# A change to a kernel

A Trainium2 kernel in raw Bass for eight cores. Each change is traced through the code before it is run; then its result is given, and at the end why.

## The inputs

From the reference program:

~~~python
kernel_name = 'mk_seq_preln_d1_jaxref_1024_330d30'
def setup_inputs(seed: int = 0):
    np.random.seed(seed)
    _w = jnp.asarray
    def _L0_attn_setup():
        import jax, jax.numpy as jnp
        import numpy as np
        KEY_DIM = 64
        key = jax.random.key(seed)
        ks = jax.random.split(key, 5)
        B, N, D, H, K, V = (2, 2048, 1024, 16, 64, 64)
        scale = 0.02
        return {'x': jax.random.normal(ks[0], (B, N, D), dtype=jnp.float32), 'query_proj': jax.random.normal(ks[1], (H, K, D), dtype=jnp.float32) * scale, 'key_proj': jax.random.normal(ks[2], (D, K), dtype=jnp.float32) * scale, 'value_proj': jax.random.normal(ks[3], (D, V), dtype=jnp.float32) * scale, 'output_proj': jax.random.normal(ks[4], (D, H, V), dtype=jnp.float32) * scale}
    _L0_attn_in = _L0_attn_setup()
    def _L0_ffn_setup():
        import jax, jax.numpy as jnp
        import numpy as np
        D_MODEL = 1024
        M = 64
        INNER = 16
        key = jax.random.key(seed)
        ks = jax.random.split(key, 9)
        def init(k, shape, fan_in):
            bound = 1.0 / np.sqrt(fan_in)
            return jax.random.uniform(k, shape, jnp.float32, -bound, bound)
        x = jax.random.normal(ks[0], (16, 4096, D_MODEL), dtype=jnp.float32)
        Win = init(ks[1], (D_MODEL, M), D_MODEL)
        bin_ = init(ks[2], (M,), D_MODEL)
        W1 = init(ks[3], (M, INNER), 1)
        b1 = init(ks[4], (M, INNER), 1)
        W2 = init(ks[5], (M, INNER), INNER)
        b2 = init(ks[6], (M,), INNER)
        Wout = init(ks[7], (M, D_MODEL), M)
        bout = init(ks[8], (D_MODEL,), M)
        return {'x': x, 'Win': Win, 'bin_': bin_, 'W1': W1, 'b1': b1, 'W2': W2, 'b2': b2, 'Wout': Wout, 'bout': bout}
    _L0_ffn_in = _L0_ffn_setup()
    _d = {
        "L0_attn_x": _L0_attn_in["x"],
        "L0_attn_query_proj": _L0_attn_in["query_proj"],
        "L0_attn_key_proj": _L0_attn_in["key_proj"],
        "L0_attn_value_proj": _L0_attn_in["value_proj"],
        "L0_attn_output_proj": _L0_attn_in["output_proj"],
        "L0_ffn_Win": _L0_ffn_in["Win"],
        "L0_ffn_bin_": _L0_ffn_in["bin_"],
        "L0_ffn_W1": _L0_ffn_in["W1"],
        "L0_ffn_b1": _L0_ffn_in["b1"],
        "L0_ffn_W2": _L0_ffn_in["W2"],
        "L0_ffn_b2": _L0_ffn_in["b2"],
        "L0_ffn_Wout": _L0_ffn_in["Wout"],
        "L0_ffn_bout": _L0_ffn_in["bout"],
    }
    _x0 = _d["L0_attn_x"]
    _d["L0_attn_x"] = jax.random.normal(jax.random.fold_in(jax.random.key(seed), 1), (4, 4096, 1024), dtype=_x0.dtype)
    del _x0
    return _d
~~~

## The kernel

This version passes the check below. Parts that the changes do not touch are left out, as marked.

~~~python
import contextlib
import math
import numpy as np
import ml_dtypes
import concourse.bass as bass
import concourse.mybir as mybir
from concourse.bass_utils import run_bass_kernel_spmd
from concourse.alu_op_type import AluOpType as ALU
F32 = mybir.dt.float32
BF16 = mybir.dt.bfloat16
AF = mybir.ActivationFunctionType
D = 1024
DCH = 8
NOWN = 2048
NFULL = 4096
NHP = 8
NK = 4
NTW = 512
NTILES = 32
NSLAB = 8
OTILES = 16
EPS = 1e-5
NPT = 8
SEGS = [(0, hp, 4 * sl, 4 * sl + 4) for sl in range(2) for hp in range(4)]
# ... lines 25 to 31 stand in the diff
OFF_NO = {t: j for j, t in enumerate(OFF_TILES)}
SEG_AT = [0]
for _c in CHUNKS:
    SEG_AT.append(SEG_AT[-1] + len(_c))
NG = SEG_AT[-1]
SEG_OF = [s for s in range(len(SEGS)) for _ in CHUNKS[s]]
NE = 6
# ... lines 39 to 44 left out
def last_part(s):
    return SEGS[s][3] == 32
def queries_of(s):
    k, i, a, b = SEGS[s]
    return [("Q", k, c) for c in ([i] if k < LAST else [2 * (i % 4), 2 * (i % 4) + 1])]
def pv_at(s, r):
    d = 1 if SEGS[s][0] == 0 else 2
    if r < d:
        return []
    if r < 3 * d:
        return list(range(3 * (r - d), 3 * (r - d) + 3))
    return [2 * r, 2 * r + 1]
def phase_a_order():
    def slab(s):
        return [("tr", i, 0) for i in range(4 * s, 4 * s + 4)] + [("K", s, 0)]
# ... lines 60 to 67 stand in the diff
QUERIES_IN = [[], [], [], [], [0, 1, 2], [3], [4, 5], [6, 7]]
def output_parts(b):
    op = [[("op", 4 * b + t, h) for h in range(2)] for t in range(4)]
    fo = [("fo", 4 * b + t, h) for t in range(4) for h in range(2)]
    return op + [[], [("s2", b, 0)], fo[0:4], fo[4:8]]
def later_order():
    o = []
    for p in range(24):
# ... lines 76 to 87 left out
        at = SEG_AT[len(SEGS) - 24 + p]
        o += [(at + 26 * n // len(uses), u) for n, u in enumerate(uses)]
    return o + [(NG, ("ot", LAST, NHP - 1))]
USES = phase_a_order()
USE_NO = {u: n for n, u in enumerate(USES)}
def needs(u):
    kind, a, b = u
    if kind == "Q":
        return [("onr", 8 * (a - 2) + b + 1 if a >= 2 else 0)]
    if kind == "E":
        return [("sev", max(USE_NO.get(q, 1 << 20) for q in queries_of(OFF_TILES[a][0])) + 1)]
    if kind == "ot":
        return [("onr", 8 * a + b + 1)]
    if kind in ("op", "oq"):
        return [("otd", heads_of(a) + 1)]
    if kind == "s2":
        return [("trd", NTILES + GROUPS[a][-1] + 1)]
    if kind == "fo":
        return [("g2c", GROUP_OF[a] + 1)]
    return []
# ... lines 108 to 111 left out
def heads_moved(n):
    k = 8 * LAST
    return 16 * (n // 2 + 1) if n < k else 16 * (k // 2) + 32 * ((n - k) // 2 + 1)
class Dry:
# ... lines 116 to 157 stand in the diff
            else:
                return None
# ... lines 160 to 248 stand in the diff
    x_oth = nc.dram_tensor("x_oth", [NOWN, D], F32, kind="ExternalInput").ap()
    wq_d = nc.dram_tensor("wq", [NHP, 128, DCH * 128], F32, kind="ExternalInput").ap()
    wk_d = nc.dram_tensor("wk", [128, DCH * 64], F32, kind="ExternalInput").ap()
# ... lines 252 to 255 left out
    w1p_d = nc.dram_tensor("w1p", [128, 8], F32, kind="ExternalInput").ap()
    b1p_d = nc.dram_tensor("b1p", [128, 8], F32, kind="ExternalInput").ap()
    w2p_d = nc.dram_tensor("w2p", [128, 8], F32, kind="ExternalInput").ap()
    bin2_d = nc.dram_tensor("bin2", [128, 1], F32, kind="ExternalInput").ap()
# ... lines 260 to 269 left out
    with st:
# ... lines 271 to 279 left out
        wkb = sbuf("wkb", [128, DCH, 128], BF16)
# ... lines 281 to 286 left out
        w1p = sbuf("w1p_s", [128, 8], F32)
        b1p = sbuf("b1p_s", [128, 8], F32)
        b1adj = sbuf("b1adj", [128, 8], F32)
        w2p = sbuf("w2p_s", [128, 8], F32)
        bin2 = sbuf("bin2_s", [128, 1], F32)
# ... lines 292 to 301 left out
        ot = sbuf("ot", [128, 2, NHP, NTW], BF16)
# ... lines 303 to 305 left out
        oacc = sbuf("oacc", [128, NHP, 2, 260], F32)
        zrec = sbuf("zrec", [128, 2, 2, 4, 1], F32)
        on = sbuf("on", [128, 2, 4, 128], BF16)
# ... lines 309 to 325 left out
        osum = obk[:, :].rearrange("p (h x) -> p h x", h=2)[:, :, 0:260]
        idl = sem("ident_load")
        small = sem("small_loads")
# ... lines 329 to 331 left out
        wkl, wvl, wpl, winl, woutl = (sem(n + "_load") for n in ("wk", "wv", "wp", "win", "wout"))
# ... lines 333 to 340 left out
        b1s = sem("b1adj_set")
        bns = sem("bn_stats")
        agg = sem("ln_aggr")
        nrm = sem("normed")
        sev = sem("side_evac")
        oev = sem("o_evac")
        rcp = sem("z_recip")
        onr = sem("o_normed")
        ffn = sem("ffn_op")
        gac = sem("g_accum")
        g2c = sem("g2_cast")
        pol = sem("poly_step")
        exv = sem("exped_by_dve")
# ... lines 354 to 367 left out
        smd = sem("side_mm")
        wkd = sem("wk_doubled")
# ... lines 370 to 376 left out
        pvd = sem("pv_mm")
        epv = sem("off_pv_mm")
        trl = [sem(f"tile_transposed{q}") for q in range(4)]
        otl = [sem(f"heads_transposed{q}") for q in range(2)]
# ... lines 381 to 389 left out
        def wait_ev(e, n):
            if n >= 0:
                e.wait_ge(sev, n + 1)
# ... lines 393 to 399 left out
        def pe_side(te, note, choose=None):
            for n in range(len(USES) + (2 * len(OFF_TILES) + len(later_order()) if choose else 0)):
                while n == len(USES) and choose() is None:
                    yield "later"
                kind, a, b = USES[n]
# ... lines 405 to 417 stand in the diff
                    parts = [(0, 3), (3, 4)] if a == 1 else [(0, 4)]
                    for t0, t1 in parts:
                        tr = USE_NO["tr", 4 * a + t1 - 1, 0]
# ... lines 421 to 465 stand in the diff
                    for c in range(4):
                        r = te.transpose(view[:, c * 128:(c + 1) * 128], on[:, b % 2, c, :], identb[:])
                elif kind in ("op", "oq"):
# ... lines 469 to 475 stand in the diff
                    te.wait_ge(otl[done % 2], heads_moved(done))
# ... lines 477 to 488 stand in the diff
                    for t in GROUPS[a]:
# ... lines 490 to 502 stand in the diff
                    te.wait_ge(g2c, gi + 1)
                    r = te.matmul(bank[:], g2b[:, t * 128:(t + 1) * 128],
                                  woutb[:, b * 512:(b + 1) * 512], start=True, stop=True)
                r.then_inc(smd, 1)
                note("smd", n + 1)
        def pv_half(te, s, h):
            k, hp, a, b = SEGS[s]
# ... lines 510 to 528 left out
        def ln_stats_a(v, li):
            q = li % 4
            wait_x(v, li)
            v.bn_stats(lnst[:, q, 0:6], xt(li)[:, 0:512])
        def ln_stats_b(v, li):
            q = li % 4
            v.bn_stats(lnst[:, q, 6:12], xt(li)[:, 512:1024]).then_inc(bns, 1)
            v.wait_ge(bns, li + 1)
            v.bn_aggr(lnmv[:, q, :], lnst[:, q, :]).then_inc(agg, 1)
        def ln_stats(v, li):
            ln_stats_a(v, li)
            ln_stats_b(v, li)
        def ln_norm(v, li):
            q = li % 4
            v.wait_ge(rsd, li + 1)
            if 4 <= li < 8:
                v.wait_ge(ptr, li - 3)
            elif li < NTILES + 4:
                if li >= 8:
                    v.wait_ge(smd, USE_NO["tr", li - 4, 0] + 1)
            else:
                v.wait_ge(trl[q], 16 * ((li - NTILES) // 4))
# ... lines 551 to 584 stand in the diff
                        v.wait_ge(onr, 8)
                    elif b == 0 and a >= 2:
                        v.wait_ge(exv, a - 1)
                    v.tensor_scalar(ez_i[a % 2][:, b * 512:(b + 1) * 512], bank[:],
                                    (127 - POLY_SHIFT) * 2.0 ** 23, 0.0, op0=ALU.add,
                                    op1=ALU.max).then_inc(sev, 1)
                elif kind == "tr":
                    v.tensor_copy(r1t[:, slab_buf(a // 4), :, (a % 4) * 128:(a % 4 + 1) * 128],
                                  bank[:, :].bitcast(BF16).rearrange("p (j t) -> p j t", t=128)
                                  ).then_inc(sev, 1)
# ... lines 595 to 613 left out
                elif kind == "s2":
                    w = 128 * len(GROUPS[a])
                    v.wait_ge(g2c, a)
                    v.tensor_copy(s2sb[:, 0:w], bank[:, 0:w]).then_inc(sev, 1)
                else:
                    t = a % 4
                    xh = xbuf[:, t, b * 512:(b + 1) * 512]
                    v.tensor_tensor(xh, xh, bank[:], op=ALU.add).then_inc(sev, 1)
                    note("sev", n + 1)
                    yield [], 75
                    v.wait_ge(sev, n + 1)
                    if a == 0 and b == 0:
# ... lines 626 to 656 stand in the diff
                    if p:
                        yield [], 75
                        v.wait_ge(ffn, f + 2 * p + 2)
                    if p == 1:
                        v.scalar_tensor_tensor(ga, hr[0][:, 0:w], b2h[:], hh, op0=ALU.add,
                                               op1=ALU.add).then_inc(gac, 1)
                    elif 1 < p < 7:
                        v.wait_ge(gac, 6 * a + p - 1)
                        v.tensor_tensor(ga, gb, hh, op=ALU.add).then_inc(gac, 1)
                    elif p == 7:
                        v.wait_ge(gac, 6 * a + 6)
                        v.tensor_tensor(g2b[:, 0:w], gb, hh, op=ALU.add).then_inc(g2c, 1)
                note("g2c", a + 1)
# ... lines 670 to 676 stand in the diff
                                op1=ALU.bitwise_or).then_inc(pol, 1)
                yield [], 75
                v.tensor_scalar(z_i, z_i, -0x800000, None, op0=ALU.bitwise_and).then_inc(pol, 1)
                yield [], 117
                v.wait_ge(pol, 5 * j + 1)
                v.scalar_tensor_tensor(eu, em, POLY[0], em, op0=ALU.add, op1=ALU.mult).then_inc(pol, 1)
                yield [], 117
                v.scalar_tensor_tensor(ew, em, POLY[2], em, op0=ALU.add, op1=ALU.mult).then_inc(pol, 1)
                yield [], 130
                v.wait_ge(pol, 5 * j + 4)
                v.scalar_tensor_tensor(ew, ew, POLY[3], z, op0=ALU.add, op1=ALU.mult).then_inc(pol, 1)
                yield [("epv", j - NE + 1)], 132
                v.wait_ge(pol, 5 * j + 5)
                if j >= NE:
                    v.wait_ge(epv, j - NE + 1)
# ... lines 692 to 699 stand in the diff
        block = st.enter_context(nc.Block())
        @block.tensor
        def _(te):
            gen = pe_side(te, lambda *a: None)
            next(gen)
            te.wait_ge(idl, 16)
            for step in range(5):
                if step < 4:
                    te.wait_ge(nrm, step + 1)
                    if step >= 2:
                        te.wait_ge(pta, step - 1)
# ... lines 711 to 729 left out
                if i == 0:
                    te.wait_ge(wkd, 1)
                if i >= 2:
                    te.wait_ge(kev, i - 1)
                for j in range(DCH):
                    r = te.matmul(kbank[i % 2], wkb[:, j, :], r1t[:, 0, j, i * 128:(i + 1) * 128],
# ... lines 736 to 742 stand in the diff
                if g + 2 < NG:
                    s = SEG_OF[g + 2]
                    k, hp, a, b = SEGS[s]
                    r = g + 2 - SEG_AT[s]
                    if r == 0 and s > 0:
                        wait_ev(te, max(USE_NO.get(q, -1) for q in queries_of(s)))
                    if s == 0:
                        te.wait_ge(kev, min(r + 2, 4))
                    elif k == 0 and hp == 0 and (a + r) % 4 == 0:
                        wait_ev(te, USE_NO["K", (a + r) // 4, 0])
                    if g >= 0:
                        te.wait_ge(ex, g + 1)
                    mc = CHUNKS[s][r]
                    for hh in range(2):
                        mm = te.matmul(sps[g % 2][:, hh * 512:(hh + 1) * 512],
                                       k2t[64 * hh:64 * hh + 64, mc * 128:(mc + 1) * 128],
                                       queries(k, hp, hh), start=True, stop=True)
# ... lines 760 to 766 stand in the diff
                    for h in pv_at(s, g - SEG_AT[s]):
                        if h == 0 and s > 0:
                            before = SEGS[s - 1]
                            if before[0] == 0:
                                te.wait_ge(oev, s)
                            else:
                                te.wait_ge(onr, 8 * before[0] + before[1] + 1)
                        if k == 0 and hp == 0 and h % 8 == 0:
                            wait_ev(te, USE_NO["V", (a + h // 2) // 4, 0])
# ... lines 776 to 782 stand in the diff
                for h in range(2):
                    for c in (NHP - 2, NHP - 1):
                        r = te.matmul(sps[t % 2][:, h * 512:(h + 1) * 512],
                                      ot[:, LAST % 2, c, t % 4 * 128:(t % 4 + 1) * 128],
# ... lines 787 to 806 left out
            te.wait_ge(g2c, len(GROUPS))
            for t in GROUPS[-1]:
                for h in range(2):
# ... lines 810 to 846 stand in the diff
                          side[1][:, :].bitcast(BF16).rearrange("p (j t) -> p j t", t=128)).then_inc(ptv, 1)
            v.wait_ge(qmm, 1)
# ... lines 849 to 873 stand in the diff
                v.tensor_tensor(xbuf[:, t % 4, :], xbuf[:, t % 4, :], sps[t % 2][:], op=ALU.add).then_inc(xad, 1)
                v.wait_ge(xad, n + 1)
                ln_stats(v, li)
                ln_norm(v, li)
# ... lines 878 to 880 left out
            for p in range(8):
                v.wait_ge(rel, p + 1)
                dst = g2b[:, 256:512] if p == 7 else gacc[p % 2][:, 0:256]
                if p == 0:
                    v.tensor_scalar(dst, zt[p % 4], w2p[:, p:p + 1], b2h[:], op0=ALU.mult,
                                    op1=ALU.add).then_inc(gtl, 1)
                else:
                    v.wait_ge(gtl, p)
                    v.scalar_tensor_tensor(dst, zt[p % 4], w2p[:, p:p + 1], gacc[(p + 1) % 2][:, 0:256],
                                           op0=ALU.mult, op1=ALU.add).then_inc(g2c if p == 7 else gtl, 1)
            for t in GROUPS[-1]:
                for h in range(2):
                    v.wait_ge(fot, 2 * (t - GROUPS[-1][0]) + h + 1)
                    xh = xbuf[:, t % 4, h * 512:(h + 1) * 512]
                    v.tensor_tensor(xh, xh, sps[t % 2][:, h * 512:(h + 1) * 512], op=ALU.add).then_inc(oad, 1)
        @block.scalar
# ... lines 897 to 910 stand in the diff
                    sc.activation(k2t[:, i * 128:(i + 1) * 128], kbank[i % 2], AF.Copy,
                                  scale=SCORE_SCALE).then_inc(kev, 1)
            for g in range(NG):
                sc.wait_ge(smm, g + 1)
                sc.activation(ptu[:, g % NPT, :], sps[g % 2][:], AF.Exp,
                              scale=0.125 / SCORE_SCALE).then_inc(ex, 1)
            sc.wait_ge(rtt, 1)
            sc.activation(r2t[:, :, 256:384], side[0][:, :].bitcast(BF16).rearrange("p (j t) -> p j t", t=128),
                          AF.Copy).then_inc(rta, 1)
            sc.wait_ge(s2t, 1)
# ... lines 921 to 936 left out
        def _(e):
            e.dma_start(wkb[:, :, 0:64], wk_d.rearrange("p (j m) -> p j m", m=64)).then_inc(wkl, 16)
# ... lines 939 to 943 left out
            e.wait_ge(pset, 1)
            for i in range(NTILES):
# ... lines 946 to 952 stand in the diff
                    e.dma_start(woutb[:], wout_d).then_inc(woutl, 16)
                if i >= 24:
                    c = i - 24
                    e.wait_ge(nrm, 8)
# ... lines 957 to 1029 left out
def host_prep(inputs):
# ... lines 1031 to 1046 left out
    wq = Wq.transpose(2, 0, 1).reshape(DCH, 128, NHP, 128)
# ... lines 1048 to 1079 left out
~~~

## The check

Each version is built for the chip and then run in the instruction-level simulator with its race detector on. The run must end, and the outputs must be finite and agree with the reference within bounds. A version can fail by a data race, a semaphore race, a deadlock, NaN or inf, wrong values, a read of memory that it has not written, or a refusal by the build. The simulator fills memory that was never written with NaN and refuses most reads of bytes that still belong to an earlier tile. The race detector takes semaphore waits and drains, with what follows from them, as order. Queue order serves between TensorE's matmuls and transposes, except in the row-tile case below; on another engine it does not order a compute instruction's write after an earlier compute instruction's read, whatever the distance. It also counts as data races, when nothing orders them, two engines on one PSUM bank and 32-partition quadrant, reads included; two matmuls from different row tiles of one tiling mode into one bank and quadrant; and two Pool instructions in which different Q7 cores both read or both write the same 16 partitions, the cores being counted from each operand's start partition. A wait on an engine's compute instruction covers its earlier compute instructions. Most reads of SBUF or PSUM bytes last written under another tensor's name are refused, padding included.

## Change 1, to the kernel above

~~~diff
--- before.py
+++ after.py
@@ -25,7 +25,7 @@
 SEGS += [(0, hp, 0, 8) for hp in range(4, NHP)]
 SEGS += [(0, hp, 4 * sl, 4 * sl + 4) for sl in range(2, NSLAB) for hp in range(NHP)]
 SEGS += [(k, hp, 0, 32) for k in range(1, NK) for hp in range(NHP)]
-OFF = {1: [1, 2, 3, 2, 3, 2, 2, 2], 2: [2, 2, 3, 2, 2, 2, 2, 2], 3: [2, 0, 0, 2, 1, 2, 1, 1]}
+OFF = {1: [2, 3, 2, 3, 2, 2, 2, 3], 2: [2, 3, 4, 3, 2, 2, 1, 2], 3: [2, 1, 1, 3, 1, 0, 3, 4]}
 OFFS = [[] if k == 0 else [(2 * o + 1) * 16 // OFF[k][i] for o in range(OFF[k][i])] for k, i, _, _ in SEGS]
 CHUNKS = [[c for c in range(a, b) if c not in OFFS[s]] for s, (_, _, a, b) in enumerate(SEGS)]
 OFF_TILES = [(s, o) for s in range(len(SEGS)) for o in range(len(OFFS[s]))]
@@ -60,8 +60,7 @@
     def q(k, *chunks):
         return [("Q", k, c) for c in chunks]
     tr = slab(1)
-    o = [("V", 0, 0)] + q(0, 1) + tr[:1] + q(0, 2) + tr[1:2] + q(0, 3) + tr[2:3] + q(0, 4) + tr[3:]
-    o += [("V", 1, 0)] + q(0, 5, 6, 7)
+    o = [("V", 0, 0)] + q(0, 1, 2) + tr[:2] + q(0, 3) + tr[2:] + q(0, 4) + [("V", 1, 0)] + q(0, 5, 6, 7)
     for s in range(2, NSLAB):
         o += slab(s) + [("V", s, 0)]
     return o + q(1, *range(NHP))
@@ -116,42 +115,75 @@
     def wait_ge(self, *a, **k):
         return self
     then_inc = matmul = transpose = tensor_copy = tensor_scalar = tensor_tensor = wait_ge
-    scalar_tensor_tensor = bn_stats = bn_aggr = wait_ge
+    scalar_tensor_tensor = bn_stats = bn_aggr = reciprocal = wait_ge
 SLOT = 92
-FIRST_SLOT = 140
+EXPED = 117
+SCORED = 49
 SCORES = 22
-SWITCH = 20
+SWITCH = 10
 HALF = 12
 PIECE = 22
-PE_LAG = 10
-TR_LAG = 6
+MARGIN = 4
+SEEN_PE = 25
+SEEN = 35
+RSTD = 125
+MOVED = {"trd": 560, "otd": 420}
+LOADED = 700
 PATIENCE = (30, 8)
 URGENT = 20
+AT_FIRST = {"pe": 2100, "dve": 2200}
+LOADS = {("x", 4): 1650, ("x", 5): 1900, ("x", 6): 2150, ("x", 7): 2400, ("x", 8): 2900, ("x", 9): 3100,
+         ("x", 10): 3300, ("x", 11): 3500}
+LOADS.update({("wq", c): 2000 + 250 * c for c in range(1, NHP)})
 def pace(pe_side, dve_sides):
-    at = {}
+    at = dict(LOADS)
     moves = []
-    now = [-2]
-    pe_lag = dve_lag = 0
+    clock = dict(AT_FIRST)
+    slot = [-2]
+    mode = ["whole"]
+    exp_at = {-2: -1 << 20, -1: -1 << 20}
     others = later_order()
     off_at = {}
     done = {"epv": 0, "E": 0}
-    def note(name, value, later=0):
-        at[name, value] = now[0] + later + (dve_lag / SLOT if name in ("sev", "exv", "nrm", "agg") else 0)
-        if name in ("trd", "otd"):
+    order = []
+    def note(name, value, by="dve"):
+        t = clock[by]
+        if by == "pe":
+            t += SEEN_PE
+        elif name in ("opd", "s2d", "ezd"):
+            t += 12
+        elif name == "agg":
+            t += RSTD
+        else:
+            t += SEEN + MOVED.get(name, 0)
+        at[name, value] = t
+        if name in MOVED:
             moves.append((name, value - 1))
-    def ok(need, lag):
-        return all(v <= 0 or at.get((name, v), 1 << 30) <= now[0] - lag for name, v in need)
+        if name == "nrm" and 4 <= value - 1 < NTILES - 4 and value + 3 >= 12:
+            at["x", value + 3] = t + LOADED
+    def ready_at(need):
+        t = 0
+        for name, v in need:
+            if v > 0:
+                if (name, v) not in at:
+                    return None
+                t = max(t, at[name, v])
+        return t
+    def ok(need, t):
+        r = ready_at(need)
+        return r is not None and r <= t
     def choose():
-        j = done["E"]
+        j, t = done["E"], clock["pe"]
         if USES[-1][0] == "E" and USES[-1][2] == 0:
             u = ("E", j, 1)
             done["E"] += 1
         else:
-            waiting = j - sum(at.get(("exv", i + 1), 1 << 30) <= now[0] + 1 for i in range(j))
-            tile = (j < len(OFF_TILES) and waiting < 2 and j - done["epv"] < NE and ok([("onr", 8)], 0)
-                    and ok(needs(("E", j, 0)), 1))
-            due = others and now[0] >= others[0][0] and ok(needs(others[0][1]), 1)
-            if tile and (not due or now[0] < others[0][0] + PATIENCE[now[0] > SEG_AT[-9]] and (waiting == 0 or USES[-1][0] != "E")):
+            waiting = j - sum(ok([("exv", i + 1)], t + SLOT) for i in range(j))
+            tile = (j < len(OFF_TILES) and waiting < 2 and j - done["epv"] < NE and ok([("onr", 8)], t)
+                    and ok(needs(("E", j, 0)), t))
+            due = others and slot[0] >= others[0][0] and ok(needs(others[0][1]), t)
+            if tile and (not due or slot[0] < others[0][0] + PATIENCE[slot[0] > SEG_AT[-9]]
+                         and (waiting == 0 or USES[-1][0] != "E")):
                 u = ("E", j, 0)
             elif due:
                 u = others.pop(0)[1]
@@ -160,89 +192,135 @@
         USE_NO[u] = len(USES)
         USES.append(u)
         return u
-    sides = {"pe": pe_side(Dry(), note, choose)}
+    sides = {"pe": pe_side(Dry(), lambda name, value: note(name, value, "pe"), choose)}
     for w, side in dve_sides.items():
         sides[w] = side(Dry(), note)
     head = {w: next(side, None) for w, side in sides.items()}
-    counts = {(w, part): {} for w in sides for part in "svp"}
-    def ready(w, lag):
+    counts = {part: {} for part in "svp"}
+    def need_of(w):
         while head[w] == "later":
             head[w] = next(sides[w], None)
             if head[w] == "later":
-                return False
-        return head[w] is not None and ok(head[w] if w == "pe" else head[w][0], lag)
-    def run(w, part):
-        counts[w, part][now[0]] = counts[w, part].get(now[0], 0) + 1
+                return None
+        return None if head[w] is None else head[w][0]
+    def run_pe(part):
+        kind = head["pe"][1]
+        want = "halves" if kind == "E" else "whole"
+        clock["pe"] += PIECE + SWITCH * (mode[0] != want)
+        mode[0] = want
+        counts[part][slot[0]] = counts[part].get(slot[0], 0) + 1
+        head["pe"] = next(sides["pe"], None)
+    def run_dve(w):
+        clock["dve"] = max(clock["dve"], ready_at(head[w][0])) + head[w][1]
+        order.append(w)
         head[w] = next(sides[w], None)
-    MADE_BY = {"smd": "pe", "sev": "ev", "exv": "po", "agg": "ln", "nrm": "ln", "g2c": "ff"}
+    def play_dve(until):
+        while True:
+            due = [j for j in range(done["epv"], len(OFF_TILES)) if ("exv", j + 1) not in at
+                   and SEG_AT[OFF_TILES[j][0] + 1] - slot[0] < URGENT]
+            can = []
+            for w in dve_sides:
+                need = need_of(w)
+                t = None if need is None else ready_at(need)
+                if t is not None:
+                    can.append((max(t, clock["dve"]), w))
+            if not can:
+                return
+            t = min(can)[0] if len(can) == 1 else min(c[0] for c in can)
+            if t > until:
+                return
+            can = [w for s, w in can if s <= t]
+            if "ff" in can and "po" in can and due and len(order) % 2:
+                can.remove("ff")
+            run_dve(can[0])
+    MADE_BY = {"smd": "pe", "sev": "ev", "exv": "po", "agg": "ln", "nrm": "ln", "g2c": "ff", "oev": "oo",
+               "onr": "oo"}
     def force(want, part):
-        n = 0
         for name, v in want:
             while v > 0 and (name, v) not in at:
+                play_dve(clock["pe"])
+                if (name, v) in at:
+                    break
                 w = MADE_BY.get(name, "ev")
-                ready(w, 0)
-                assert head[w] not in (None, "later"), (name, v, now, w)
-                n += force(head[w] if w == "pe" else head[w][0], part)
+                w = "l0" if w == "ln" and v <= NTILES else w
+                need = need_of(w)
+                assert need is not None, (name, v, slot, w)
+                force(need, part)
                 if (name, v) not in at:
-                    run(w, part)
-                    n += w == "pe"
-        return n
-    for g in range(-2, NG + 1):
-        now[0] = g
-        slot = SLOT if g >= 16 else FIRST_SLOT
-        forced = 0
+                    if w == "pe":
+                        clock["pe"] = max(clock["pe"], ready_at(need))
+                        run_pe(part)
+                    else:
+                        run_dve(w)
+            if v > 0 and part:
+                clock["pe"] = max(clock["pe"], at[name, v]) if MADE_BY.get(name) != "pe" else clock["pe"]
+    def wanted(g):
+        s = SEG_OF[g]
+        mc = CHUNKS[s][g - SEG_AT[s]]
+        want = [("sev", USE_NO[q] + 1) for q in queries_of(s) if q != ("Q", 0, 0)]
+        return want + [("sev", USE_NO.get(("K", mc // 4, 0), -1) + 1)]
+    for g in range(-2, NG):
+        slot[0] = g
         if g + 2 < NG:
-            s = SEG_OF[g + 2]
-            mc = CHUNKS[s][g + 2 - SEG_AT[s]]
-            want = [("sev", USE_NO[q] + 1) for q in queries_of(s) if q != ("Q", 0, 0)]
-            want.append(("sev", USE_NO.get(("K", mc // 4, 0), -1) + 1))
+            want = wanted(g + 2)
             if g == -2:
                 want.append(("sev", USE_NO["V", 0, 0] + 1))
-            forced += force(want, "s")
-        ends = [s for s in range(len(SEGS)) if g == SEG_AT[s + 1]]
-        for s in ends:
-            if last_part(s):
-                note("onr", 8 * SEGS[s][0] + SEGS[s][1] + 1)
-                note("otd", 8 * SEGS[s][0] + SEGS[s][1] + 1, TR_LAG)
-            dve_lag += 110 if last_part(s) else 75
-        if g < 0 or g >= NG:
-            continue
-        s = SEG_OF[g]
-        r, n = g - SEG_AT[s], len(CHUNKS[s])
-        halves = pv_at(s, r)
-        want = [("sev", USE_NO["V", CHUNKS[s][h // 2] // 4, 0] + 1) for h in halves]
-        off = [j for j in range(done["epv"], len(OFF_TILES)) if OFF_TILES[j][0] == s]
-        if off and not (6 <= r and ok([("exv", off[0] + 1)], 1) or r >= n - 1 - len(off)):
-            off = []
-        off_at[g] = off[:1]
-        forced += force(want + [("exv", j + 1) for j in off[:1]], "v")
-        for j in off[:1]:
-            note("epv", j + 1)
-            done["epv"] += 1
-        pe_lag = min(pe_lag + PIECE * forced, PE_LAG)
-        t = SCORES + HALF * (len(halves) + 2 * len(off[:1])) + (SWITCH if halves or forced else 0)
-        switch = 0 if halves or forced else SWITCH
-        while ready("pe", 0.5):
-            if pe_lag + t + switch + PIECE - slot > PE_LAG:
+            force(want, "s")
+            clock["pe"] = max(clock["pe"] + SWITCH * (mode[0] != "halves"), exp_at[g] + EXPED)
+            exp_at[g + 2] = max(exp_at[g + 1] + SLOT, clock["pe"] + SCORED)
+            clock["pe"] += SCORES
+            mode[0] = "halves"
+        if g >= 0:
+            s = SEG_OF[g]
+            r, n = g - SEG_AT[s], len(CHUNKS[s])
+            halves = pv_at(s, r)
+            want = [("sev", USE_NO["V", CHUNKS[s][h // 2] // 4, 0] + 1) for h in halves]
+            if 0 in halves and s > 0:
+                want.append(("oev", s) if SEGS[s - 1][0] == 0 else ("onr", 8 * SEGS[s - 1][0] + SEGS[s - 1][1] + 1))
+            play_dve(clock["pe"])
+            off = [j for j in range(done["epv"], len(OFF_TILES)) if OFF_TILES[j][0] == s]
+            if off and not (6 <= r and ok([("exv", off[0] + 1)], clock["pe"]) or r >= n - 1 - len(off)):
+                off = []
+            off_at[g] = off[:1]
+            force(want + [("exv", j + 1) for j in off[:1]], "v")
+            if halves:
+                clock["pe"] = max(clock["pe"], exp_at[g] + EXPED) + SWITCH * (mode[0] != "whole")
+                mode[0] = "whole"
+            clock["pe"] += HALF * (len(halves) + 2 * len(off[:1]))
+            for j in off[:1]:
+                note("epv", j + 1, "pe")
+                done["epv"] += 1
+            if g + 1 == SEG_AT[s + 1]:
+                note("pvd", s + 1, "pe")
+        while True:
+            limit = exp_at[g + 2] + SLOT - SCORED - MARGIN if g + 2 in exp_at else 1 << 40
+            play_dve(clock["pe"])
+            need = need_of("pe")
+            if need is None:
                 break
-            run("pe", "p")
-            t += switch + PIECE
-            switch = 0
-        pe_lag = max(0, pe_lag + t - slot)
-        room = slot + (20 if g + 1 in SEG_AT else 115)
-        due = [j for j in range(done["epv"], len(OFF_TILES)) if ("exv", j + 1) not in at
-               and SEG_AT[OFF_TILES[j][0] + 1] - g < URGENT]
-        for w in dve_sides:
-            while not (w == "ff" and due and g % 2) and ready(w, 1) and dve_lag + head[w][1] <= room:
-                dve_lag += head[w][1]
-                run(w, "p")
-        dve_lag = max(0, dve_lag - slot)
-    now[0] = NG + TR_LAG
-    while ready("pe", -TR_LAG) or ready("ev", -TR_LAG):
-        w = "pe" if ready("pe", -TR_LAG) else "ev"
-        head[w] = next(sides[w], None)
-    assert not others and all(head[w] in (None, "later") for w in sides), (others, head)
-    return counts, moves, off_at
+            open_end = g + 3 < NG and ready_at(wanted(g + 3)) is None
+            t = ready_at(need)
+            if t is None:
+                play_dve(limit)
+                t = ready_at(need)
+                if t is None:
+                    break
+            whole = head["pe"][1] != "E"
+            start = max(clock["pe"], t)
+            end = start + PIECE + SWITCH * (mode[0] != ("whole" if whole else "halves")) + SWITCH * whole
+            if g + 3 < NG and not open_end:
+                limit = max(limit, ready_at(wanted(g + 3)) - 2)
+            if end > limit and not (open_end and start <= clock["pe"]):
+                break
+            clock["pe"] = start
+            run_pe("p")
+    slot[0] = NG
+    while others or any(need_of(w) is not None for w in sides):
+        clock["pe"] += SLOT
+        play_dve(clock["pe"])
+        if need_of("pe") is not None and ok(need_of("pe"), clock["pe"]):
+            head["pe"] = next(sides["pe"], None)
+    return counts, moves, off_at, order, exp_at
 def build_nc():
     nc = bass.Bass("TRN2", target_bir_lowering=False)
     x_own = nc.dram_tensor("x_own", [NOWN, D], F32, kind="ExternalInput").ap()
@@ -405,13 +483,13 @@
                 bank = side[n % 2]
                 free = ("sev", n - 1)
                 if kind == "tr":
-                    yield [free, ("nrm", a + 1)]
+                    yield [free, ("nrm", a + 1)], kind
                     wait_ev(te, n - 2)
                     te.wait_ge(nrm, a + 1)
                     view = bank[:, :].bitcast(BF16)
                     for j in range(DCH):
                         if j == 4:
-                            yield []
+                            yield [], kind
                         r = te.transpose(view[:, j * 128:(j + 1) * 128],
                                          r1u[:, a % 4, j * 128:(j + 1) * 128], identb[:])
                 elif kind == "K":
@@ -421,45 +499,45 @@
                         cols = slice(128 * t0, 128 * t1)
                         for j in range(DCH):
                             if j == 0:
-                                yield [free, ("sev", tr + 1)]
+                                yield [free, ("sev", tr + 1)], kind
                                 wait_ev(te, n - 2)
                                 wait_ev(te, tr)
                             elif j % (4 if t1 - t0 == 1 else 1) == 0:
-                                yield []
+                                yield [], kind
                             r = te.matmul(bank[:, cols], wkb[:, j, :], r1t[:, slab_buf(a), j, cols],
                                           start=(j == 0), stop=(j == DCH - 1))
                 elif kind == "V":
-                    yield [free]
+                    yield [free], kind
                     if a == 0:
                         te.wait_ge(wvl, 16)
                     wait_ev(te, n - 2)
                     for sl in range(4):
                         if sl:
-                            yield []
+                            yield [], kind
                         for j in range(DCH):
                             r = te.matmul(bank[:, sl * 64:(sl + 1) * 64],
                                           r1t[:, slab_buf(a), j, sl * 128:(sl + 1) * 128],
                                           wvb[:, j, :], start=(j == 0), stop=(j == DCH - 1))
                 elif kind == "Q":
-                    yield [free] + needs(USES[n])
+                    yield [free, ("wq", b if a == 0 else 0)] + needs(USES[n]), kind
                     if a == 0:
                         te.wait_ge(wql[b], 16)
                     wait_ev(te, n - 2)
                     for j in range(DCH):
                         if j:
-                            yield []
+                            yield [], kind
                         r = te.matmul(bank[:], wqb[:, b, j, :], r1t[:, a, j, :],
                                       start=(j == 0), stop=(j == DCH - 1))
                 elif kind == "E":
                     seg, o = OFF_TILES[a]
-                    yield [free] + needs(USES[n])
+                    yield [free] + needs(USES[n]), kind
                     wait_ev(te, n - 2)
                     wait_ev(te, max(USE_NO[q] for q in queries_of(seg)))
                     c = OFFS[seg][o]
                     r = te.matmul(bank[:], k2t[64 * b:64 * b + 64, c * 128:(c + 1) * 128],
                                   queries(SEGS[seg][0], SEGS[seg][1], b), start=True, stop=True)
                 elif kind == "ot":
-                    yield [free] + needs(USES[n])
+                    yield [free] + needs(USES[n]), kind
                     wait_ev(te, n - 2)
                     te.wait_ge(onr, 8 * a + b + 1)
                     view = bank[:, :].bitcast(BF16)
@@ -469,7 +547,7 @@
                     blk, t = a // 4, a % 4
                     heads = NHP if kind == "op" else NHP - 2
                     done = heads_of(a)
-                    yield [free] + needs(USES[n])
+                    yield [free] + needs(USES[n]), kind
                     if a == 0 and b == 0:
                         te.wait_ge(wpl, 16 * DCH)
                     wait_ev(te, n - 2)
@@ -477,12 +555,12 @@
                     te.wait_ge(otl[1 - done % 2], heads_moved(done - 1))
                     for c in range(heads):
                         if c:
-                            yield []
+                            yield [], kind
                         r = te.matmul(bank[:], ot[:, blk % 2, c, t * 128:(t + 1) * 128],
                                       wpb[:, c, b * 512:(b + 1) * 512],
                                       start=(c == 0), stop=(c == heads - 1))
                 elif kind == "s2":
-                    yield [free] + needs(USES[n])
+                    yield [free] + needs(USES[n]), kind
                     if a == 0:
                         te.wait_ge(winl, 16)
                     wait_ev(te, n - 2)
@@ -490,13 +568,13 @@
                         te.wait_ge(trl[t % 4], 16 * (t // 4 + 1))
                     for j in range(DCH):
                         if j:
-                            yield []
+                            yield [], kind
                         w = 128 * len(GROUPS[a])
                         r = te.matmul(bank[:, 0:w], winb[:, j, :], r2t[:, j, 0:w],
                                       start=(j == 0), stop=(j == DCH - 1))
                 else:
                     gi, t = GROUP_OF[a], a % 4
-                    yield [free] + needs(USES[n])
+                    yield [free] + needs(USES[n]), kind
                     if a == 0 and b == 0:
                         te.wait_ge(woutl, 16)
                     wait_ev(te, n - 2)
@@ -551,34 +629,19 @@
             v.tensor_scalar(r1u[:, q, :], xt(li), lnmv[:, q, 0:1], rstd[:, q, :],
                             op0=ALU.subtract, op1=ALU.mult).then_inc(nrm, 1)
         def evac_side(v, note):
-            stats = norms = 4
             for n in range(len(USES) + 2 * len(OFF_TILES) + len(later_order())):
                 while n >= len(USES):
                     if len(USE_NO) == len(phase_a_order()) + 2 * len(OFF_TILES) + len(later_order()):
                         return
                     yield "later"
                 kind, a, b = USES[n]
-                ahead = [u[1] for u in USES[n:n + 4] if u[0] == "tr" and n]
-                while ahead and stats <= ahead[-1]:
-                    yield [], 70
-                    ln_stats_a(v, stats)
-                    yield [], 90
-                    ln_stats_b(v, stats)
-                    stats += 1
-                    note("agg", stats)
-                ahead = [u[1] for u in USES[n:n + 2] if u[0] == "tr" and n]
-                while ahead and norms <= ahead[-1]:
-                    yield [("agg", norms + 1)], 82
-                    ln_norm(v, norms)
-                    norms += 1
-                    note("nrm", norms)
                 bank = side[n % 2]
                 need = [("smd", n + 1)]
                 if kind == "E":
                     need += [("onr", 8), ("exv", a - 1)]
                 elif kind == "s2":
                     need += [("g2c", a)]
-                yield need, 42 if kind in ("V", "ot") else 70
+                yield need, 36 if kind in ("V", "ot") else 62
                 v.wait_ge(smd, n + 1)
                 if kind == "E":
                     if b == 0 and a == 0:
@@ -626,31 +689,47 @@
                         v.wait_ge(boutl, 16)
                     v.tensor_tensor(xh, xh, boutbc[:, b * 512:(b + 1) * 512], op=ALU.add).then_inc(bad, 1)
                 note("sev", n + 1)
-                note((kind, a, b), 1, -1)
+                if kind in ("op", "s2", "E") and (kind == "s2" or b == 1):
+                    note({"op": "opd", "s2": "s2d", "E": "ezd"}[kind], a + 1)
+        def key_norm_side(v, note):
+            for li in range(4, NTILES):
+                yield [("x", li)], 62
+                ln_stats_a(v, li)
+                yield [], 96
+                ln_stats_b(v, li)
+                note("agg", li + 1)
+                yield [("agg", li + 1), ("smd", USE_NO["tr", li - 4, 0] + 1 if li >= 8 else 0)], 76
+                ln_norm(v, li)
+                note("nrm", li + 1)
         def norm_side(v, note):
             for a in range(GROUPS[-1][0]):
                 li = NTILES + a
-                yield [(("op", a, 1), 1)], 70
+                yield [("opd", a + 1)], 62
                 v.wait_ge(sev, USE_NO["op", a, 1] + 1)
                 ln_stats_a(v, li)
-                yield [], 90
+                yield [], 96
                 ln_stats_b(v, li)
                 note("agg", li + 1)
-                yield [("agg", li + 1)], 82
+                yield [("agg", li + 1)], 76
                 ln_norm(v, li)
-                note("trd", li + 1, TR_LAG)
+                note("trd", li + 1)
         def ffn_side(v, note):
             for a in range(len(GROUPS) - 1):
                 w, f = 128 * len(GROUPS[a]), 16 * a
                 for p in range(8):
-                    yield [(("s2", a, 0), 1)], 60
+                    yield [("s2d", a + 1)], 58
+                    if p == 0 and a == 0:
+                        v.wait_ge(small, 16 * 5)
+                        v.scalar_tensor_tensor(b1adj[:], w1p[:], bin2[:], b1p[:], op0=ALU.mult,
+                                               op1=ALU.add).then_inc(b1s, 1)
+                        v.wait_ge(b1s, 1)
                     if p == 0:
                         v.wait_ge(sev, USE_NO["s2", a, 0] + 1)
                     z, hh = hz[p % 2][:, 0:w], hr[p % 2][:, 0:w]
                     ga, gb = gacc[p % 2][:, 0:w], gacc[(p + 1) % 2][:, 0:w]
                     v.tensor_scalar(z, s2sb[:, 0:w], w1p[:, p:p + 1], b1adj[:, p:p + 1],
                                     op0=ALU.mult, op1=ALU.add).then_inc(ffn, 1)
-                    yield [], 60
+                    yield [], 58
                     v.wait_ge(ffn, f + 2 * p + 1)
                     v.tensor_scalar(hh, z, 0.0, w2p[:, p:p + 1], op0=ALU.max,
                                     op1=ALU.mult).then_inc(ffn, 1)
@@ -670,7 +749,7 @@
         def poly_side(v, note):
             for j in range(len(OFF_TILES)):
                 z, z_i = ez[j % 2], ez_i[j % 2]
-                yield [(("E", j, 1), 1)], 75
+                yield [("ezd", j + 1)], 75
                 v.wait_ge(sev, USE_NO["E", j, 1] + 1)
                 v.wait_ge(exv, j) if j else None
                 v.tensor_scalar(em_i, z_i, 0x7FFFFF, 0x3F800000, op0=ALU.bitwise_and,
@@ -692,8 +771,36 @@
                 v.scalar_tensor_tensor(peb[:, j % NE, :], eu, POLY[1], ew, op0=ALU.add,
                                        op1=ALU.mult).then_inc(exv, 1)
                 note("exv", j + 1)
-        counts, moves, off_at = pace(pe_side, {"ev": evac_side, "ln": norm_side, "ff": ffn_side,
-                                               "po": poly_side})
+        def out_side(v, note):
+            for s, (k, hp, a, b) in enumerate(SEGS):
+                yield [("pvd", s + 1)], 62 if k == 0 else 0
+                v.wait_ge(pvd, s + 1)
+                if k == 0:
+                    if a == 0:
+                        v.tensor_copy(oacc[:, hp], osum).then_inc(oev, 1)
+                    else:
+                        v.tensor_tensor(oacc[:, hp], oacc[:, hp], osum, op=ALU.add).then_inc(oev, 1)
+                note("oev", s + 1)
+                if last_part(s):
+                    yield [], 110
+                    n = 8 * k + hp
+                    src = oacc[:, hp] if k == 0 else osum
+                    src = src.rearrange("p h (c e) -> p h c e", e=65)
+                    if k == 0:
+                        v.wait_ge(oev, s + 1)
+                    if n >= 2:
+                        v.wait_ge(otl[n % 2], heads_moved(n - 2))
+                    v.reciprocal(zrec[:, n % 2], src[:, :, :, 64:65]).then_inc(rcp, 1)
+                    v.wait_ge(rcp, n + 1)
+                    r = v.tensor_tensor(on[:, n % 2].rearrange("p c (h e) -> p h c e", h=2),
+                                        src[:, :, :, 0:64], zrec[:, n % 2].to_broadcast([128, 2, 4, 64]),
+                                        op=ALU.mult)
+                    r.then_inc(onr, 1)
+                    note("onr", n + 1)
+                    note("otd", n + 1)
+        counts, moves, off_at, order, exp_at = pace(
+            pe_side, {"oo": out_side, "ev": evac_side, "l0": key_norm_side, "ln": norm_side,
+                      "ff": ffn_side, "po": poly_side})
         def run(gen, n):
             for _ in range(n):
                 next(gen, None)
@@ -736,7 +843,7 @@
                                   start=(j == 0), stop=(j == DCH - 1))
                 r.then_inc(kmm, 1)
             for g in range(-2, NG):
-                run(gen, counts["pe", "s"].get(g, 0))
+                run(gen, counts["s"].get(g, 0))
                 if g == -2:
                     te.wait_ge(pset, 1)
                     te.wait_ge(qev, 2)
@@ -760,7 +867,7 @@
                     mm.then_inc(smm, 1)
                 else:
                     te.wait_ge(ex, g + 1)
-                run(gen, counts["pe", "v"].get(g, 0))
+                run(gen, counts["v"].get(g, 0))
                 if g >= 0:
                     s = SEG_OF[g]
                     k, hp, a, b = SEGS[s]
@@ -776,7 +883,7 @@
                         pv_half(te, s, h)
                     for j in off_at[g]:
                         pv_off(te, j)
-                run(gen, counts["pe", "p"].get(g, 0))
+                run(gen, counts["p"].get(g, 0))
             run(gen, 1 << 20)
             wait_ev(te, USE_NO["ot", LAST, NHP - 1])
             for t in GROUPS[-1]:
@@ -810,37 +917,15 @@
                     te.matmul(sps[t % 2][:, h * 512:(h + 1) * 512],
                               g2b[:, t % 4 * 128:(t % 4 + 1) * 128], woutb[:, h * 512:(h + 1) * 512],
                               start=False, stop=True).then_inc(fot, 1)
-        def o_out(v, s):
-            k, hp, a, b = SEGS[s]
-            v.wait_ge(pvd, s + 1)
-            if k == 0:
-                if a == 0:
-                    v.tensor_copy(oacc[:, hp], osum).then_inc(oev, 1)
-                else:
-                    v.tensor_tensor(oacc[:, hp], oacc[:, hp], osum, op=ALU.add).then_inc(oev, 1)
-            if last_part(s):
-                n = 8 * k + hp
-                src = oacc[:, hp] if k == 0 else osum
-                src = src.rearrange("p h (c e) -> p h c e", e=65)
-                if k == 0:
-                    v.wait_ge(oev, s + 1)
-                if n >= 2:
-                    v.wait_ge(otl[n % 2], heads_moved(n - 2))
-                v.reciprocal(zrec[:, n % 2], src[:, :, :, 64:65]).then_inc(rcp, 1)
-                v.wait_ge(rcp, n + 1)
-                r = v.tensor_tensor(on[:, n % 2].rearrange("p c (h e) -> p h c e", h=2),
-                                    src[:, :, :, 0:64], zrec[:, n % 2].to_broadcast([128, 2, 4, 64]),
-                                    op=ALU.mult)
-                r.then_inc(onr, 1)
         @block.vector
         def _(v):
             ln_stats(v, 0)
             ln_stats(v, 1)
             ln_norm(v, 0)
+            ln_stats(v, 2)
             ln_norm(v, 1)
-            ln_stats(v, 2)
+            ln_stats(v, 3)
             ln_norm(v, 2)
-            ln_stats(v, 3)
             ln_norm(v, 3)
             v.wait_ge(ptr, 4)
             v.tensor_copy(r1t[:, 0, :, 384:512],
@@ -849,25 +934,13 @@
             v.tensor_copy(qt[:, 0, 0, 0:384], obk[:, 512:896]).then_inc(qev, 1)
             v.wait_ge(qmm, 2)
             v.tensor_copy(qt[:, 0, 0, 384:512], qbank[3]).then_inc(qev, 1)
-            evac, norm, ffns, poly = (f(v, lambda *a: None) for f in (evac_side, norm_side, ffn_side,
-                                                                      poly_side))
-            def side_work(g, part):
-                run(evac, counts["ev", part].get(g, 0))
-                run(norm, counts["ln", part].get(g, 0))
-                run(ffns, counts["ff", part].get(g, 0))
-                run(poly, counts["po", part].get(g, 0))
-            for gen in (evac, norm, ffns, poly):
+            sides = {"oo": out_side(v, lambda *a: None), "ev": evac_side(v, lambda *a: None),
+                     "l0": key_norm_side(v, lambda *a: None), "ln": norm_side(v, lambda *a: None),
+                     "ff": ffn_side(v, lambda *a: None), "po": poly_side(v, lambda *a: None)}
+            for gen in sides.values():
                 next(gen)
-            for g in range(-2, NG + 1):
-                side_work(g, "s")
-                if g > 0 and g in SEG_AT:
-                    o_out(v, SEG_AT.index(g) - 1)
-                if g == SEG_AT[32]:
-                    v.wait_ge(small, 16 * 5)
-                    v.scalar_tensor_tensor(b1adj[:], w1p[:], bin2[:], b1p[:], op0=ALU.mult, op1=ALU.add)
-                side_work(g, "v")
-                side_work(g, "p")
-            run(evac, 1 << 20)
+            for w in order:
+                next(sides[w], None)
             for n, t in enumerate(GROUPS[-1]):
                 li = NTILES + t
                 v.wait_ge(opt, n + 1)
@@ -897,14 +970,15 @@
         def _(sc):
             sc.wait_ge(wset, 1)
             sc.activation(warm[:], warm[:], AF.Exp)
-            sc.wait_ge(wkl, 16)
-            sc.activation(wkb[:, :, 64:128], wkb[:, :, 0:64], AF.Copy).then_inc(wkd, 1)
             for step in range(5):
                 if step < 3:
                     sc.wait_ge(ptr, step + 1)
                     sc.activation(r1t[:, 0, :, step * 128:(step + 1) * 128],
                                   side[step % 2][:, :].bitcast(BF16).rearrange("p (j t) -> p j t", t=128),
                                   AF.Copy).then_inc(pta, 1)
+                if step == 0:
+                    sc.wait_ge(wkl, 16)
+                    sc.activation(wkb[:, :, 64:128], wkb[:, :, 0:64], AF.Copy).then_inc(wkd, 1)
                 i = step - 1
                 if i >= 0:
                     sc.wait_ge(kmm, i + 1)
@@ -946,7 +1020,7 @@
                 rstd_of(e, i)
                 if i == 2:
                     e.dma_start(wvb[:], wv_d.rearrange("p (j m) -> p j m", m=64)).then_inc(wvl, 16)
-                for c in {2: [1], 3: [2], 4: [3], 5: [4], 6: [5], 7: [6], 8: [7]}.get(i, []):
+                for c in {2: [1], 3: [2, 3], 4: [4], 5: [5], 6: [6], 7: [7]}.get(i, []):
                     e.dma_start(wqb[:, c], wq_d[c].rearrange("p (j m) -> p j m", m=128)).then_inc(wql[c], 16)
                 if i == 20:
                     e.dma_start(winb[:], win_d.rearrange("p (j m) -> p j m", m=128)).then_inc(winl, 16)
~~~

### Trace

**Step 1. The hunks in order.**
- `OFF`: more off tiles per segment.
- `phase_a_order`: Q, tr and K1 reordered on `side[n % 2]`.
- `Dry`: gains `reciprocal`.
- `pace`: rewritten on two clocks. It returns `counts` for PE only and `order`, one list for DVE.
- `pe_side`: every yield of needs becomes a pair (needs, kind).
- `evac_side`: loses the key LayerNorm, which moves to `key_norm_side`. Notes `opd`, `s2d`, `ezd` appear.
- `ffn_side`: takes over the `b1adj` write, with `b1s`.
- `out_side`: replaces `o_out`.
- `block.vector`: a new start and `for w in order`.
- `block.scalar`: the `wkb` copy moves behind the first `pta`.
- Pool: `wqb[:, 3]` to `wqb[:, 7]` load one tile earlier.

**Step 2. Counts from `OFF`.** The sums go from 17+17+9 = 43 to 20+19+15 = 54. NG goes from 1024-43 = 981 to 970, so its parity flips. Does the tail, which reuses `sps[t % 2]`, depend on parity? For g = 968 and 969 PE takes the else branch `te.wait_ge(ex, g + 1)`, so both banks have been read before the tail. With four tiles the chunks are 4, 12, 20, 28; with three they are 5, 16, 26. All are distinct and below 32. A segment of n = 28 has `pv_at` give 0..11 over r = 2..5, then 2r and 2r+1, ending at 55. Every half appears once.

**Step 3. Place of off tiles.** The forced rule is `r >= n - 1 - len(off)`. With four tiles and n = 28 they fall at the latest on r = 23, 24, 25, 26, before the last half at r = 27. None comes before r = 6, so none precedes the opening half. The `peb` ring has 6 slots. `choose` asks `j - done["epv"] < NE`, and `poly_side` yields and waits for `epv` at j - 5. The ring is guarded.

**Step 4. Phase A order.** The uses are V0, Q1, Q2, tr4, tr5, Q3, tr6, tr7, K1, Q4, V1, Q5, Q6, Q7. K1 is split (0,3),(3,4) and waits `wait_ev(te, tr)` for tiles 6 and 7, both earlier uses. Does Q3 wait for a load that depends on something later? `wqb[:, 3]` is issued after `rstd_of(e, 3)`, which needs the statistics of tile 3, made before the side work. Q4 needs tile 4's statistics and Q7 those of tile 7; tr4 to tr7 precede both. The map covers 1 to 7. No cycle arises.

**Step 5. LayerNorm buffers.** In `key_norm_side`, stats of li follow norm of li - 1. `lnst[:, q]` for li = 8 was last read by aggr 4, and `ln_norm(4)` waited `rsd`, which follows `agg`. `bn_aggr` overwrites `lnmv[:, q]` after `v.wait_ge(bns, li + 1)`, a wait on a DVE instruction issued after `ln_norm(li - 4)`, which it therefore covers. `r1u[:, q]` is guarded by `ptr` for 4..7 and by `smd` of tr(li - 4) for 8..35; the generator names that `smd` as a need. The opening with stats 2 before norm 1 uses separate slots 2 and 1.
Can `norm_side` run before `key_norm_side` ends and upset the `bns` count? It needs `opd`, made by an op use. Those come after all tr uses, so tile 31 is normed first.

**Step 6. `x` times in the model.** `LOADS` gives 4..11. `note("nrm", li + 1)` sets x at li + 4 once that is at least 12: li = 8 gives x 12 and li = 27 gives x 31. Every key exists, so `ready_at` returns a number for the head.

**Step 7. Replay.** Does the real stream take the same steps as the dry one? The dry run drops `"later"` in `need_of` without recording it. The real generators meet complete `USES` and never yield it. Both begin with one `next`. PE replays s, scores, v, halves, p, the model's order. The DVE list grows in `run_dve` only. The last loop plays DVE until nothing is left, and `run(gen, 1 << 20)` finishes PE. Closed.

**Step 8. Deadlock between lists.** A DVE item is listed only once its needs are in `at`. E evacuation needs `onr` 8 and `exv` a - 1, the same as its waits. `out_side` needs `pvd`, noted when g + 1 equals `SEG_AT[s + 1]`. For the first half of s > 0 the model forces `oev` s or `onr`, matching the PE wait. `wait_ge(otl[...], heads_moved(n - 2))` is not among the needs. The move follows `onr` n - 1, already earlier on DVE; in the `moves` queue it may sit behind a `trd` move. A next block's `trd` comes after that block's op, which follows the previous s2 in `output_parts`. The queue's own waits are left out, so this rests on the printed order.

**Step 9. Can the build stop in `force`?** `wanted(g + 3)` indexes `USE_NO[q]`. Queries of the next pass are placed in segments 4 to 7 of the pass before, dozens of slots ahead, so a missing key is unlikely. `force` of `exv` could reach the assertion if E j was never chosen. At most two tiles wait, and the forced one is the oldest. Seg 32 needs two tiles in 30 slots, with `onr` 8 made near its start. `trd` has no `MADE_BY` entry, but s2 is chosen only when its need holds. The integer pacing cannot be run in full by hand, so some doubt stays.

**Step 10. `out_side` data.** `oacc[:, hp]` is read and written again eight segments later at most. PE waited `oev` s before the halves of s, so `pvd` s + 1 carries the earlier adds. `zrec` and `on` slot n % 2 are freed by `otl`, and the reciprocal is waited on through `rcp`. For k ≥ 1 `osum` is overwritten only after `onr`. The split into two steps adds no unguarded access.

**Step 11. `b1adj`.** The write comes after `small` 80, increments `b1s`, and `v.wait_ge(b1s, 1)` precedes the first `tensor_scalar` that reads it. No printed line increments `b1s` elsewhere. A later reader on ACT follows work that DVE made after this wait. In `ffn_side`, `hr[0]` at p = 2 is written after the `ffn` wait on its own z, issued after the p = 1 add, so that read is covered whatever is interleaved.

**Step 12. ACT start.** PE's first K matmul waits `wkd`. ACT now needs `ptr` 1 first, and PE transposes step 0 and step 1 before K. At step 2 PE waits `pta` 1, which ACT issues before `wkl`. No loop forms.

**Step 13. E buffers.** `ez[a % 2]` is rewritten after `exv` a - 1, hence after the poly of a - 2. `em` is rewritten after `exv` j. Interleaving ffn or out steps between poly steps touches other names.

**Step 14. Weighing.** No printed line gives a race, missing data or a changed value. The remaining risks are an assertion or key error in the new pacing, and a cycle through the unseen move queue. The riskiest new access is the interleaved `b1adj` read, closed by `v.wait_ge(b1s, 1)`. The riskiest order is the single DVE list, closed by listing an item only when its needs are in `at`. A pass is expected.

Verdict before the run: it passes the check (chance of passing: 80 in 100).

### Result

The version passed the check. It also gave the right result on a Trainium2 chip.

## Why change 1 passed

A near version deadlocked:

~~~text
DeadlockException: Deadlock detected!
simulate(): machine quiescent with 5 timeline(s) still parked — deadlock:
  Core 0: PE is stuck at I-13209 (EventSemaphore, just before kernel.py:892): sem_side_evac (Sem141) is 244 and must be >= 245. Everything found on this core that adds to it has run; DVE I-15344 (TensorTensor, kernel.py:676) is the last in program order.
  Core 0: SP is stuck at I-17850 (EventSemaphore, just before kernel.py:1096): sem_tail_out_added (Sem159) is 0 and must be >= 1. DVE I-15398 (TensorTensor, kernel.py:968) would add 1, but comes 48 instructions after I-15350, where DVE is stuck; 3 more instructions would add to it.
[cut]
~~~

From that version to this one:

~~~diff
--- before.py
+++ after.py
@@ -316,5 +316,5 @@
             run_pe("p")
     slot[0] = NG
-    while others or any(head[w] not in (None, "later") for w in sides):
+    while others or any(need_of(w) is not None for w in sides):
         clock["pe"] += SLOT
         play_dve(clock["pe"])
~~~

The weakest place is the end of `pace`. The DVE list `order` is now the only thing that drives the vector side generators. The removed text had `run(evac, 1 << 20)` after its loop, and the new text has only `for w in order`. An evacuation missing from `order` is never issued, while PE finishes all its uses with `run(gen, 1 << 20)` and waits for them.

`evac_side` yields `"later"` when it has caught up with `USES`. PE can then append the last use through `choose`, which empties `others`. At that moment the stored head of `ev` still says `"later"`, although there is work to do. The passing loop tests `need_of(w) is not None`. `need_of` advances a `"later"` head, finds the new use and keeps the loop going until `play_dve` has listed it.

The near version tested `head[w] not in (None, "later")`, so a stale `"later"` counted as finished. Its message fits: PE is stuck with `sem_side_evac` at 244 where 245 is needed, and everything found that adds to it has run. One evacuation is absent from the DVE program, likely that of the last use. DVE, stuck at I-15350, and SP, short of `sem_tail_out_added`, likely follow from it. The deciding rule comes from the code; the message confirms the missing increment.

The trace in hindsight. Step 7 came closest: it saw that `"later"` is dropped and said "The last loop plays DVE until nothing is left". It did not test how the loop judges a stale `"later"`, the point on which the near version broke.

False steps:
- Step 1: "more off tiles per segment". The total rises from 43 to 53, but some segments lose tiles: the third entry of `OFF[1]` goes from 3 to 2 and the sixth of `OFF[3]` from 2 to 0.
- Step 2: "20+19+15 = 54". `OFF[1]` sums to 19, so the total is 53 and NG is 971. "Its parity flips" is false: 981 and 971 are both odd. The last two trips are 969 and 970.
- Step 5: the generator "names that `smd` as a need" for 8..35. `key_norm_side` does so for 8..31, but `norm_side`, which makes 32..35, names `opd` and `agg` and not that `smd`.
- Step 9: "Seg 32 needs two tiles". Pass k = 1 starts at segment 60.

Steps 8 and 9 left the move queue and the assertions open; the pass settles both for this build.

To carry over. When a planner's recorded list replaces a final drain of a generator, check that its ending test advances generators parked on a "nothing yet" marker, so that work appended last is still listed.
